# A change to a kernel

A Trainium2 kernel in raw Bass. Each change is traced through the code before it is run; then its result is given, and at the end why.

## The inputs

From the reference program:

~~~python
kernel_name = 'mk_seq_preln_d2_jaxref_r4_0a4b6d'
~~~

The reference program's inputs, by name, type and shape:

~~~text
L0_attn_x: float32 [16, 512, 256]
L0_attn_w_qkv: float32 [256, 3072]
L0_attn_w_out: float32 [1024, 256]
L0_attn_ln_g: float32 [256]
L0_attn_ln_b: float32 [256]
L0_attn_mem_beta: float32 [1, 16, 1, 1]
L0_ffn_gate_w: float32 [8, 256]
L0_ffn_correction_bias: float32 [8]
L0_ffn_Wg: float32 [8, 256, 128]
L0_ffn_Wu: float32 [8, 256, 128]
L0_ffn_Wd: float32 [8, 128, 256]
L0_ffn_Wg_s: float32 [256, 128]
L0_ffn_Wu_s: float32 [256, 128]
L0_ffn_Wd_s: float32 [128, 256]
L1_attn_ln1_g: float32 [256]
L1_attn_ln1_b: float32 [256]
L1_attn_WQ: float32 [256, 256]
L1_attn_bQ: float32 [256]
L1_attn_WK: float32 [256, 256]
L1_attn_bK: float32 [256]
L1_attn_WV: float32 [256, 256]
L1_attn_bV: float32 [256]
L1_attn_WO: float32 [256, 256]
L1_attn_bO: float32 [256]
L1_attn_Wg: float32 [256, 256]
L1_attn_bg: float32 [256]
L1_attn_A: float32 [64]
L1_attn_Bw: float32 [256, 64]
L1_attn_Cw: float32 [64, 256]
L1_attn_ln2_g: float32 [256]
L1_attn_ln2_b: float32 [256]
L1_attn_W1: float32 [256, 1024]
L1_attn_b1: float32 [1024]
L1_attn_W2: float32 [1024, 256]
L1_attn_b2: float32 [256]
L1_ffn_gate_w: float32 [8, 256]
L1_ffn_w_gate: float32 [8, 128, 256]
L1_ffn_w_up: float32 [8, 128, 256]
L1_ffn_w_down: float32 [8, 256, 128]
~~~

## The kernel

This version passes the check below. Parts that the changes do not touch are left out, as marked.

~~~python
# ... lines 1 to 9 stand in the diff
P = 128
D = 256
DC = D // P
SEQ = 512
T = SEQ // P
NSEQ = 16
EPS = 1e-5
class Order:
    def __init__(self, eng, sem):
        self.eng, self.sem, self.n, self.base, self.per = eng, sem, 0, 0, 0
    def link(self, ins):
        ins.then_inc(self.sem, 1)
        self.n += 1
        self.eng.wait_ge(self.sem, self.base + self.n)
    def step(self, it):
        if isinstance(it, int) and it == 0:
            self.start = self.n
        elif not self.per:
            self.per = self.n
        if self.per:
            self.base = self.start + it * self.per
        else:
            self.base = self.start
        self.n = 0
# ... lines 34 to 45 left out
def three(nc, out, w, x, start, stop, **options):
    nc.tensor.matmul(out, w[0], x[0], start=start, stop=False, **options)
    nc.tensor.matmul(out, w[1], x[0], start=False, stop=False, **options)
    return nc.tensor.matmul(out, w[0], x[1], start=False, stop=stop, **options)
def moe_phase(nc, name, src, dst, wg_d, wu_d, wd_d, gate_d, bias_d, lower_d, half_d, ident_d, shared):
    E = wg_d.shape[1]
    E0 = 1 if shared else 0
    NE = E - E0
# ... lines 54 to 57 left out
    src_v = src.rearrange("(n t p) d -> n p t d", t=T, p=P)
    dst_v = dst.rearrange("(n t p) d -> n p t d", t=T, p=P)
    with ExitStack() as ctx:
        def sb(nm, shape, dt=F32):
            return ctx.enter_context(nc.sbuf_tensor(f"{name}_{nm}", shape, dt))
        def ps(nm, shape):
            return ctx.enter_context(nc.psum_tensor(f"{name}_{nm}", shape, F32))
        def sem(nm):
            return ctx.enter_context(nc.semaphore(f"{name}_{nm}"))
        wgu_raw = sb("wgu_raw", [P, 2, E * DC * P])
        wd_raw = sb("wd_raw", [P, E * D])
        gate = sb("gate", [P, DC, NE])
# ... lines 70 to 73 left out
        bias = sb("bias", [P, NE])
        lower = sb("lower", [P, NE, NE])
        half = sb("half", [P, T])
        eps = sb("eps", [P, T])
        ident = sb("ident", [P, P])
        x_in = sb("x_in", [P, 2, T, D])
        acc = sb("acc", [P, T, D])
        xn = sb("xn", [P, T, D])
        xT = sb("xT", [P, DC, SEQ])
        xT_hi = sb("xT_hi", [P, 2, DC, SEQ], F32R)
        xT_lo = sb("xT_lo", [P, 2, DC, SEQ], F32R)
        stats = sb("stats", [P, T, 6])
        mv = sb("mv", [P, T, 2])
        var = sb("var", [P, T])
        rstd = sb("rstd", [P, T])
        carrier = sb("carrier", [P, 1])
        s_sb = sb("s_sb", [P, 2, SEQ])
        h_sb = sb("h_sb", [P, 2, SEQ])
        h_hi = sb("h_hi", [P, 2, SEQ], F32R)
        h_lo = sb("h_lo", [P, 2, SEQ], F32R)
        score = sb("score", [P, T, NE])
        score_c = sb("score_c", [P, T, NE])
        top = sb("top", [P, T])
        rw = sb("rw", [P, T])
# ... lines 98 to 101 left out
        total = sb("total", [P, T])
        cw = sb("cw", [P, 2, T, NE])
        xT_ps = ps("xT_ps", [P, DC, SEQ])
        gu_ps = ps("gu_ps", [P, 2, 2, SEQ])
        y_ps = ps("y_ps", [P, T, D])
        logits = xT_ps[:, 0, 0:T * NE].rearrange("p (t e) -> p t e", e=NE)
        loaded = sem("loaded")
        split = sem("split")
        x_loaded = sem("x_loaded")
        var_ready = sem("var_ready")
        rstd_ready = sem("rstd_ready")
        xn_ready = sem("xn_ready")
        xT_in_psum = sem("xT_in_psum")
        xT_ready = sem("xT_ready")
        hi_ready = sem("hi_ready")
        lo_ready = sem("lo_ready")
        logits_ready = sem("logits_ready")
        top_ready = sem("top_ready")
        sig_ready = sem("sig_ready")
        routed = sem("routed")
        gu_ready = sem("gu_ready")
        silu_ready = sem("silu_ready")
        h_ready = sem("h_ready")
        hhi_ready = sem("hhi_ready")
        hlo_ready = sem("hlo_ready")
        y_ready = sem("y_ready")
        acc_done = sem("acc_done")
        stored = sem("stored")
        dve_order = sem("dve_order")
        pool_order = sem("pool_order")
        LOADS = 8 if shared else 7
        def slot(par, e):
            return (par * E + e) % 2
        block = ctx.enter_context(nc.Block())
        @block.sync
        def _(sp):
            sp.dma_start(x_in[:, 0], src_v[0]).then_inc(x_loaded, 16)
            sp.dma_start(wgu_raw[:, 0, :], wg_d.rearrange("p e c i -> p (e c i)")).then_inc(loaded, 16)
            sp.dma_start(wgu_raw[:, 1, :], wu_d.rearrange("p e c i -> p (e c i)")).then_inc(loaded, 16)
            sp.dma_start(wd_raw[:], wd_d.rearrange("p e d -> p (e d)")).then_inc(loaded, 16)
            sp.dma_start(gate[:], gate_d).then_inc(loaded, 16)
            sp.dma_start(lower[:], lower_d).then_inc(loaded, 16)
            sp.dma_start(half[:], half_d).then_inc(loaded, 16)
            sp.dma_start(ident[:], ident_d).then_inc(loaded, 16)
            if shared:
                sp.dma_start(bias[:], bias_d).then_inc(loaded, 16)
            def body(it, par):
                if not last_step(it):
                    sp.wait_ge(var_ready, it + 1)
                    if not first_step(it):
                        sp.wait_ge(acc_done, (it - 1) * T * E + T)
                    sp.dma_start(x_in[:, 1 - par], sequence(src_v, it + 1)).then_inc(x_loaded, 16)
                sp.wait_ge(acc_done, (it + 1) * T * E)
                sp.dma_start(sequence(dst_v, it), acc[:]).then_inc(stored, 16)
            steps(sp, body)
            sp.wait_ge(stored, 16 * NSEQ)
        @block.gpsimd
        def _(pool):
            order = Order(pool, pool_order)
            pool.wait_ge(loaded, 16 * LOADS)
            order.link(nc.gpsimd.memset(eps[:], EPS))
            def body(it, par):
                order.step(it)
                pool.wait_ge(var_ready, it + 1)
                order.link(nc.gpsimd.tensor_tensor(var[:], mv[:, :, 1], eps[:], ALU.add))
                nc.gpsimd.tensor_tensor(rstd[:], var[:], half[:], ALU.pow).then_inc(rstd_ready, 1)
            steps(pool, body)
        @block.scalar
        def _(act):
            def evacuate(it, k):
                act.wait_ge(xT_in_psum, it * NT + k + 1)
                if k:
                    act.wait_ge(logits_ready, it + 1)
                elif not first_step(it):
                    act.wait_ge(lo_ready, it)
                nc.scalar.copy(xT[:], xT_ps[:]).then_inc(xT_ready, 1)
            def scores(it):
                if shared:
                    act.wait_ge(logits_ready, it + 1)
                    if not first_step(it):
                        act.wait_ge(routed, it)
                    nc.scalar.activation(score[:], logits, ACT.Sigmoid).then_inc(sig_ready, 1)
                else:
                    act.wait_ge(top_ready, it + 1)
                    nc.scalar.activation(rw[:], top[:], ACT.Sigmoid).then_inc(sig_ready, 1)
            def hi_copy(it, par):
                act.wait_ge(xT_ready, (it + 1) * NT)
                if not (isinstance(it, int) and it < 2):
                    act.wait_ge(gu_ready, (it - 1) * E)
                nc.scalar.copy(xT_hi[:, par], xT[:]).then_inc(hi_ready, 1)
            def silu(it, par, e):
                k = slot(par, e)
                act.wait_ge(gu_ready, it * E + e + 1)
                if not (first_step(it) and e < 2):
                    act.wait_ge(h_ready, it * E + e - 1)
                nc.scalar.activation(s_sb[:, k, :], gu_ps[:, k, 0, :], ACT.Silu).then_inc(silu_ready, 1)
            def h_hi_copy(it, par, e):
                k = slot(par, e)
                act.wait_ge(h_ready, it * E + e + 1)
                if not (first_step(it) and e < 2):
                    act.wait_ge(y_ready, (it * E + e - 1) * YB)
                nc.scalar.copy(h_hi[:, k, :], h_sb[:, k, :]).then_inc(hhi_ready, 1)
            act.wait_ge(loaded, 16 * LOADS)
            nc.scalar.copy(wgu_hi[:], wgu_raw[:])
            nc.scalar.copy(wd_hi[:].rearrange("p e d -> p (e d)"), wd_raw[:]).then_inc(split, 1)
# ... lines 207 to 230 left out
        def _(dve):
            order = Order(dve, dve_order)
            link = order.link
            nc.vector.memset(carrier[:], 0.0)
            def stats_of(it, par):
                dve.wait_ge(x_loaded, (it + 1) * 16)
                for t in range(T):
                    last = nc.vector.bn_stats(stats[:, t, :], x_in[:, par, t, :])
                link(last)
                nc.vector.memset(carrier[:], 0.0)
                for t in range(T):
                    last = nc.vector.bn_aggr(mv[:, t, :], stats[:, t, :])
                last.then_inc(var_ready, 1)
            def normalise(it, par):
                dve.wait_ge(rstd_ready, it + 1)
                if not first_step(it):
                    dve.wait_ge(xT_in_psum, it * NT)
                for t in range(T):
                    last = nc.vector.tensor_scalar(xn[:, t, :], x_in[:, par, t, :], mv[:, t, 0:1], rstd[:, t:t + 1], ALU.subtract, ALU.mult)
                last.then_inc(xn_ready, 1)
# ... lines 251 to 274 left out
            def weights_top4(it, par):
# ... lines 276 to 279 left out
                nc.vector.scalar_tensor_tensor(cw[:, par], cw[:, par], 2.5, total[:].unsqueeze(2).to_broadcast([P, T, NE]), ALU.mult, ALU.mult).then_inc(routed, 1)
            def best_logit(it):
                dve.wait_ge(logits_ready, it + 1)
# ... lines 283 to 286 left out
            def scale(it):
# ... lines 288 to 295 left out
            def times_up(it, par, e):
                k = slot(par, e)
                dve.wait_ge(silu_ready, it * E + e + 1)
                if not (first_step(it) and e < 2):
                    dve.wait_ge(hhi_ready, it * E + e - 1)
                    dve.wait_ge(hlo_ready, it * E + e - 1)
                nc.vector.tensor_tensor(h_sb[:, k, :], s_sb[:, k, :], gu_ps[:, k, 1, :], ALU.mult).then_inc(h_ready, 1)
# ... lines 303 to 308 left out
            def accumulate(it, par, e):
# ... lines 310 to 371 left out
        def _(pe):
            wgu = [w[:].rearrange("p u (e c i) -> p u e c i", e=E, c=DC) for w in (wgu_hi, wgu_lo)]
# ... lines 374 to 385 left out
            def router(it):
                pe.wait_ge(xT_ready, it * NT + 1)
                for t in range(T):
                    for c in range(DC):
                        last = nc.tensor.matmul(logits[:, t, :], xT[:, c, t * P:(t + 1) * P], gate[:, c, :], start=(c == 0), stop=(c == DC - 1))
                last.then_inc(logits_ready, 1)
            def gate_up(it, par, e):
# ... lines 393 to 401 left out
            def down(it, par, e):
# ... lines 403 to 437 left out
SEGS = SEQ // SEG
# ... lines 439 to 448 left out
def attn0_phase(nc, x, out, wqk_d, wv_d, wo_d, lng_d, lnb_d, beta_rows_d, beta_heads_d, cos_d, sin_d, mask_d, sel_d, selbc_d, eps4_d, half_d, ident_d):
    x_v = x.rearrange("(n t p) d -> n p t d", t=T, p=P)
    out_v = out.rearrange("(n t p) d -> n p t d", t=T, p=P)
    sems = []
    with ExitStack() as ctx:
        def sb(nm, shape, dt=F32, c=ctx):
            return c.enter_context(nc.sbuf_tensor(f"a_{nm}", shape, dt))
        def ps(nm, shape):
            return ctx.enter_context(nc.psum_tensor(f"a_{nm}", shape, F32))
        def sem(nm):
            sems.append(nc.alloc_semaphore(f"a_{nm}"))
            return sems[-1]
# ... lines 461 to 463 left out
        wqk = [sb(f"wqk_{h}", [P, 2, PAIRS, DC, P], F32R) for h in ("hi", "lo")]
        wv = [sb(f"wv_{h}", [P, DC, HEADS * DH], F32R) for h in ("hi", "lo")]
        wo = [sb(f"wo_{h}", [P, PAIRS, D], F32R) for h in ("hi", "lo")]
        selbc = sb("selbc", [8, 2, P], F32R)
        loaded = sem("loaded")
        hi_split = sem("hi_split")
        lo_split = sem("lo_split")
        with ExitStack() as c1:
# ... lines 472 to 475 left out
            block = c1.enter_context(nc.Block())
# ... lines 477 to 479 left out
            def _(sp):
                sp.dma_start(wqk_raw[:], wqk_d).then_inc(loaded, 16)
                sp.dma_start(wv_raw[:], wv_d).then_inc(loaded, 16)
                sp.dma_start(wo_raw[:], wo_d).then_inc(loaded, 16)
                sp.dma_start(selbc_raw[:], selbc_d).then_inc(loaded, 16)
            @block.scalar
            def _(act):
                act.wait_ge(loaded, 64)
                for hi, lo, raw in flat:
                    nc.scalar.copy(hi, raw).then_inc(hi_split, 1)
            @block.vector
            def _(dve):
                dve.wait_ge(loaded, 64)
                nc.vector.tensor_copy(selbc[:].rearrange("k a p -> k (a p)"), selbc_raw[:])
                for n, (hi, lo, raw) in enumerate(flat):
                    dve.wait_ge(hi_split, n + 1)
                    nc.vector.tensor_tensor(lo, raw, hi.bitcast(F32), ALU.subtract).then_inc(lo_split, 1)
# ... lines 497 to 503 left out
        sel = sb("sel", [P, 2, 4])
        eps4 = sb("eps4", [4, 1])
        half = sb("half", [P, T])
        eps = sb("eps", [P, T])
        ident = sb("ident", [P, P])
        ones = sb("ones", [P, SEGS])
        carrier = sb("carrier", [P, 1])
# ... lines 511 to 513 left out
        xT = sb("xT", [P, DC, SEQ])
        xT_hi = sb("xT_hi", [P, DC, SEQ], F32R)
        xT_lo = sb("xT_lo", [P, DC, SEQ], F32R)
        stats = sb("stats", [P, T, 6])
        mv = sb("mv", [P, T, 2])
        lnt = sb("lnt", [P, 4, T])
        rstd = sb("rstd", [P, T])
# ... lines 521 to 553 left out
        y_ps = ps("y_ps", [P, SEQ])
# ... lines 555 to 558 left out
        var_ready = sem("var_ready")
        rstd_ready = sem("rstd_ready")
        xn_ready = sem("xn_ready")
        xT_in_psum = sem("xT_in_psum")
        xT_ready = sem("xT_ready")
# ... lines 564 to 597 left out
        y_ready = sem("y_ready")
        acc_done = sem("acc_done")
        stored = sem("stored")
        dve_order = sem("dve_order")
        pool_order = sem("pool_order")
# ... lines 603 to 605 left out
        block = ctx.enter_context(nc.Block())
# ... lines 607 to 838 left out
            def normalise(it, g, j, Y):
                dve.wait_ge(bc_ready, Y + 1)
                after(dve, y_ready, buffers_free(j, Y))
                nc.vector.tensor_tensor(sqn[:, g, j], sT[:, 0], a_ps[:], ALU.mult)
                nc.vector.tensor_tensor(skn[:, g, j], sT[:, 1], b_ps[:], ALU.mult).then_inc(norm_done, 1)
# ... lines 844 to 1074 left out
def attn1_phase(nc, x, out, wqk_d, wvg_d, bw_d, cw_d, wo_d, w1_d, w2_d, spread_d, cols_d, rows_d, b1_d, a_d, window_d, half_d, ident_d):
    x_v = x.rearrange("(n t p) d -> n p t d", t=T, p=P)
    out_v = out.rearrange("(n t p) d -> n p t d", t=T, p=P)
    with ExitStack() as ctx:
        def sb(nm, shape, dt=F32, c=ctx):
            return c.enter_context(nc.sbuf_tensor(f"c_{nm}", shape, dt))
        def ps(nm, shape):
            return ctx.enter_context(nc.psum_tensor(f"c_{nm}", shape, F32))
        def sem(nm):
            return ctx.enter_context(nc.semaphore(f"c_{nm}"))
        def halves(nm, shape):
            return [sb(f"{nm}_{h}", shape, F32R) for h in ("hi", "lo")]
# ... lines 1087 to 1094 left out
        loaded = sem("loaded")
# ... lines 1096 to 1105 left out
            def _(sp):
                sp.dma_start(spread_raw[:], spread_d).then_inc(loaded, 16)
                for hi, lo, raw, src in parts:
                    sp.dma_start(raw[:], src).then_inc(loaded, 16)
            @block.scalar
            def _(act):
                act.wait_ge(loaded, 16 * (len(parts) + 1))
                nc.scalar.copy(spread[:].rearrange("p a b m -> p (a b m)"), spread_raw[:])
                for hi, lo, raw, src in parts:
                    nc.scalar.copy(hi, raw[:]).then_inc(hi_split, 1)
            @block.vector
            def _(dve):
                for n, (hi, lo, raw, src) in enumerate(parts):
                    dve.wait_ge(hi_split, n + 1)
                    nc.vector.tensor_tensor(lo, raw[:], hi.bitcast(F32), ALU.subtract).then_inc(lo_split, 1)
        cols = sb("cols", [P, 12])
        rows = sb("rows", [P, 4, D])
        b1 = sb("b1", [P, MF])
        a = sb("a", [P, 1])
        half = sb("half", [P, T])
        eps = sb("eps", [P, T])
        ident = sb("ident", [P, P])
# ... lines 1128 to 1130 left out
        carrier = sb("carrier", [P, 1])
        table = sb("table", [P, 1])
# ... lines 1133 to 1135 left out
        xb = sb("xb", [P, T, D])
        stats = sb("stats", [P, T, 6])
        mv = sb("mv", [P, T, 2])
# ... lines 1139 to 1145 left out
        gate = sb("gate", [P, T, D])
# ... lines 1147 to 1172 left out
        y_ps = s_ps[:].rearrange("p s h k -> p (s h) k")
        const_in = sem("const_in")
        const_ready = sem("const_ready")
        x_loaded = sem("x_loaded")
        var_ready = sem("var_ready")
        rstd_ready = sem("rstd_ready")
        hn_ready = sem("hn_ready")
        hT_in_psum = sem("hT_in_psum")
        hT_ready = sem("hT_ready")
        hhi_ready = sem("hhi_ready")
        hlo_ready = sem("hlo_ready")
# ... lines 1184 to 1224 left out
        y_in_psum = sem("y_in_psum")
        result_ready = sem("result_ready")
        stored = sem("stored")
        dve_order = sem("dve_order")
        pool_order = sem("pool_order")
        CONSTS = 7
        block = ctx.enter_context(nc.Block())
# ... lines 1232 to 1247 left out
            def load(it):
                sp.wait_ge(hn_ready, it)
                sp.wait_ge(xb_ready, it)
                sp.dma_start(x_in[:], sequence(x_v, it)).then_inc(x_loaded, 16)
# ... lines 1252 to 1259 left out
        def _(pool):
            order = Order(pool, pool_order)
# ... lines 1262 to 1264 left out
            def inverse_deviations(it):
                pool.wait_ge(var_ready, it + 1)
                order.link(nc.gpsimd.tensor_tensor(lnt[:, 0], mv[:, :, 1], eps[:], ALU.add))
                order.link(nc.gpsimd.tensor_tensor(lnt[:, 1], lnt[:, 0], half[:], ALU.pow))
                order.link(nc.gpsimd.tensor_tensor(lnt[:, 2], lnt[:, 1], lnt[:, 1], ALU.mult))
                order.link(nc.gpsimd.tensor_tensor(lnt[:, 0], lnt[:, 2], mv[:, :, 1], ALU.mult))
                order.link(nc.gpsimd.tensor_tensor(lnt[:, 2], lnt[:, 0], eps[:], ALU.add))
                order.link(nc.gpsimd.tensor_tensor(lnt[:, 3], lnt[:, 2], half[:], ALU.pow))
                nc.gpsimd.tensor_tensor(lnt[:, 4], lnt[:, 1], lnt[:, 3], ALU.mult).then_inc(rstd_ready, 1)
# ... lines 1274 to 1289 left out
            def normalise(it, n):
                i = n // PAIRS1
                pool.wait_ge(inv_ready, it * NS + n + 1)
                p = prob[:, n % 4, :, keys_of(i)]
                nc.gpsimd.tensor_tensor(p, p, inv[:, n % 4].unsqueeze(2).to_broadcast([P, 2, KB])[:, :, keys_of(i)], ALU.mult).then_inc(norm_ready, 1)
# ... lines 1295 to 1328 left out
        def _(act):
            act.wait_ge(const_in, 16 * CONSTS)
            act.wait_ge(const_ready, 1)
            def h_hi(it, c):
                act.wait_ge(hT_ready, it * DC + c + 1)
                after(act, in_in_psum, it)
                nc.scalar.copy(hT_hl[0][:, c], hT[:, c]).then_inc(hhi_ready, 1)
# ... lines 1336 to 1429 left out
        def _(dve):
            order = Order(dve, dve_order)
# ... lines 1432 to 1457 left out
            def h_lo(it, c):
                dve.wait_ge(hhi_ready, it * DC + c + 1)
                nc.vector.tensor_tensor(hT_hl[1][:, c], hT[:, c], hT_hl[0][:, c].bitcast(F32), ALU.subtract).then_inc(hlo_ready, 1)
# ... lines 1461 to 1492 left out
            def ao_lo(it, t):
                dve.wait_ge(aohi_ready, it * T + t + 1)
                nc.vector.tensor_tensor(aoT_hl[1][:], oT[t], aoT_hl[0][:].bitcast(F32), ALU.subtract).then_inc(aolo_ready, 1)
# ... lines 1496 to 1500 left out
            def gate_scale(it):
                dve.wait_ge(gate_ready, it + 1)
                nc.vector.tensor_scalar(gate[:], gate[:], 1.0, 0.5, ALU.add, ALU.mult).then_inc(gate_done, 1)
# ... lines 1504 to 1514 left out
            def h2_lo(it, c):
                dve.wait_ge(h2hi_ready, it * DC + c + 1)
                nc.vector.tensor_tensor(h2T_hl[1][:, c], h2T[:, c], h2T_hl[0][:, c].bitcast(F32), ALU.subtract).then_inc(h2lo_ready, 1)
            def ff_lo(it, m):
                dve.wait_ge(ffhi_ready, it * MF + m + 1)
                nc.vector.tensor_tensor(ff_hl[1][:, m % 2], ff[:, m % 2], ff_hl[0][:, m % 2].bitcast(F32), ALU.subtract).then_inc(fflo_ready, 1)
            def result_of(it, t):
                if t == 0:
                    dve.wait_ge(y_in_psum, (it + 1) * MF)
                    dve.wait_ge(res_ready, (it + 1) * T)
                nc.vector.tensor_tensor(res[:, t], y_ps[:, t], res[:, t], ALU.add).then_inc(result_ready, 1)
# ... lines 1526 to 1594 left out
        def _(pe):
# ... lines 1596 to 1603 left out
            def h_transposes(it, c):
                if c == 0:
                    pe.wait_ge(hn_ready, it + 1)
                    after(pe, k4_ready, it * PAIRS1)
                else:
                    pe.wait_ge(hT_ready, it * DC + c)
                transpose_chunk(hn, ab_ps[:, 1], c).then_inc(hT_in_psum, 1)
# ... lines 1611 to 1614 left out
            def queries_keys(it, a, m):
                if a:
                    pe.wait_ge(qlo_ready, it * 2 * DC + (2 - m))
                elif m:
                    pe.wait_ge(hlo_ready, (it + 1) * DC)
# ... lines 1620 to 1705 left out
            def mlp1(it, m):
                if m == 0:
                    pe.wait_ge(h2lo_ready, (it + 1) * DC)
                if m < 2:
                    pe.wait_ge(vg_ready, (it + 2) * T if not last_step(it) else NSEQ * T)
# ... lines 1711 to 1713 left out
            def mlp2(it, m):
# ... lines 1715 to 1720 left out
                last.then_inc(y_in_psum, 1)
# ... lines 1722 to 1728 left out
            def body(it):
                spread_qk(it, 0)
                spread_qk(it, 1)
                for n in range(NS + LAG_P):
# ... lines 1733 to 1741 left out
                        mix(it, (n - 17) // 8)
                    if n in (27, 30) and not last_step(it):
                        h_transposes(it + 1, (n - 27) // 3)
                if not last_step(it):
                    queries_keys(it + 1, 0, 1)
                mix(it, T - 1)
                if not last_step(it):
                    queries_keys(it + 1, 0, 0)
                    queries_keys(it + 1, 1, 1)
                    queries_keys(it + 1, 1, 0)
                    values_gates(it + 1, 0)
                    values_gates(it + 1, 1)
                    values_gates(it + 1, 2)
                h2_transposes(it)
                if not last_step(it):
                    values_gates(it + 1, 3)
                    state_input(it + 1)
                mlp1(it, 0)
                mlp1(it, 1)
                for m in range(MF):
                    mlp2(it, m)
# ... lines 1763 to 1774 stand in the diff
def experts_by_chunks(w):
    import numpy as np
    return np.reshape(w, (w.shape[0], DC, P, P)).transpose(2, 0, 1, 3)
def common_tables():
    import numpy as np
    return dict(half_d=np.full((P, T), -0.5, np.float32), ident_d=np.eye(P, dtype=np.float32))
def attn0_layout(w_qkv, w_out, ln_g, ln_b, mem_beta):
    import numpy as np
    f32 = np.float32
    inner = HEADS * DH
    evens_first = np.concatenate([np.arange(0, DH, 2), np.arange(1, DH, 2)])
    qk = w_qkv[:, :2 * inner].reshape(DC, P, 2, PAIRS, 2, DH)[..., evens_first].transpose(1, 2, 3, 0, 4, 5).reshape(P, -1)
    beta = mem_beta.reshape(PAIRS, 2)
    freqs = (f32(10000.0) ** (-np.arange(0, DH, 2, dtype=f32) / f32(DH))).astype(f32)
    angles = (np.arange(SEQ, dtype=f32)[None, :] * freqs[:, None]).astype(f32)
    sines = np.sin(angles).astype(f32)
    part = np.arange(P)
    head = part // DH
    sel = np.zeros((P, 2, 4), f32)
    selbc = np.zeros((8, 2, P), f32)
    for a in range(2):
        sel[part, a, 2 * a + head] = 1
        for half in range(2):
            selbc[4 * half + 2 * a + head, a, part] = 1
    return dict(
        wqk_d=qk, wv_d=by_chunks(w_qkv[:, 2 * inner:]), wo_d=w_out.reshape(PAIRS, P, D).transpose(1, 0, 2).reshape(P, -1),
        lng_d=ln_g.reshape(DC, P).T, lnb_d=ln_b.reshape(DC, P).T,
        beta_rows_d=np.repeat(beta.T, SEQ // 16, axis=0), beta_heads_d=np.broadcast_to(beta.reshape(1, HEADS), (P, HEADS)),
        cos_d=np.tile(np.cos(angles), (4, 1)).astype(f32), sin_d=np.concatenate([-sines, sines, -sines, sines]),
        mask_d=np.where(np.arange(SEG)[None, :] <= part[:, None] % SEG, 0, -1e30).astype(f32),
        sel_d=sel, selbc_d=selbc.reshape(8, -1), eps4_d=np.array([[1e-6], [1e-6], [0], [0]], f32), **common_tables())
def ffn0_layout(gate_w, correction_bias, Wg, Wu, Wd, Wg_s, Wu_s, Wd_s):
    import numpy as np
    E = gate_w.shape[0]
    wg, wu, wd = (np.concatenate([s[None], w]) for s, w in ((Wg_s, Wg), (Wu_s, Wu), (Wd_s, Wd)))
# ... lines 1810 to 1817 stand in the diff
    lower = np.arange(E)[None, :] < np.arange(E)[:, None]
    return dict(gate_d=by_chunks(gate_w.T).reshape(P, DC, E), lower_d=np.broadcast_to(lower.astype(np.float32), (P, E, E)))
def attn1_layout(ln1_g, ln1_b, WQ, bQ, WK, bK, WV, bV, WO, bO, Wg, bg, A, Bw, Cw, ln2_g, ln2_b, W1, b1, W2, b2):
    import numpy as np
    f32 = np.float32
    by_feature = lambda a: a.reshape(DC, P).T
    spread = np.zeros((P, 4, 4, P), f32)
    p = np.arange(P)
    quarter, s, d = p // (2 * DH1), p // DH1 % 2, p % DH1
    for r in range(4):
        m = s * 4 * DH1 + r * DH1 + d
        spread[p, quarter, r % 2, m] = DH1 ** -0.5
        spread[p, quarter, 2 + r // 2, m] = 1
    wo = np.pad(WO.reshape(H1, DH1, D), ((0, 0), (0, ROWS - DH1), (0, 0)))
    q, k = np.arange(P)[:, None], np.arange(P)[None, :]
    window = np.concatenate([np.where(k > q, 0, -1e30), np.where(k <= q, 0, -1e30)], 1).astype(f32)
    return dict(
        wqk_d=by_chunks(np.concatenate([WQ, WK], 1)), wvg_d=by_chunks(np.concatenate([WV, Wg], 1)),
        bw_d=by_chunks(np.concatenate([Bw, Bw], 1)), cw_d=np.concatenate([Cw, Cw]), wo_d=wo.reshape(OC, P, D).transpose(1, 0, 2).reshape(P, -1), spread_d=spread.reshape(P, -1), w1_d=by_chunks(W1),
        w2_d=W2.reshape(MF, P, D).transpose(1, 0, 2).reshape(P, -1),
        cols_d=np.concatenate([by_feature(ln1_g), by_feature(ln1_b), by_feature(bQ), by_feature(bK), by_feature(ln2_g), by_feature(ln2_b)], 1),
        rows_d=np.broadcast_to(np.stack([bV, bg, bO, b2]), (P, 4, D)), b1_d=b1.reshape(MF, P).T, a_d=np.concatenate([A, A])[:, None],
        window_d=window, **common_tables())
def kernel(**inputs):
# ... lines 1842 to 1852 left out
    def feed(name, a):
        feeds[name] = np.ascontiguousarray(a)
        return nc.dram_tensor(name, feeds[name].shape, mybir.dt.from_np(feeds[name].dtype), kind="ExternalInput").ap()
# ... lines 1856 to 1859 left out
    result = run_bass_kernel_spmd(nc, [feeds], core_ids=[0])
    return result.results[0]["out_0_dram"].reshape(x.shape)
~~~

## The check

Each version is built for the chip and then run in the instruction-level simulator with its race detector on. The run must end, and the outputs must be finite and agree with the reference within bounds. A version can fail by a data race, a semaphore race, a deadlock, NaN or inf, wrong values, a read of memory that it has not written, or a refusal by the build. The simulator fills memory that was never written with NaN and refuses most reads of bytes that still belong to an earlier tile.

## Change 1, to the kernel above

~~~diff
--- before.py
+++ after.py
@@ -1,9 +1,11 @@
+import itertools
 from contextlib import ExitStack
 import concourse.bass as bass
 from concourse import mybir
 F32 = mybir.dt.float32
 F32R = mybir.dt.float32r
 BF16 = mybir.dt.bfloat16
+I32 = mybir.dt.int32
 ALU = mybir.AluOpType
 ACT = mybir.ActivationFunctionType
 AX = mybir.AxisListType
@@ -1763,12 +1765,431 @@
                     if m + 2 < MF:
                         mlp1(it, m + 2)
             bodies(pe, body)
+class Signal:
+    def __init__(self, sem, count, at=lambda i: True, step=1):
+        self.sem, self.step, self.seen = sem, step, {}
+        self.total = list(itertools.accumulate(step if at(i) else 0 for i in range(count)))
+    def wait(self, eng, i):
+        value = self.total[min(i, len(self.total) - 1)] if i >= 0 else 0
+        if value > self.seen.get(eng, 0):
+            self.seen[eng] = value
+            eng.wait_ge(self.sem, value)
+    def by(self, ins, step=None):
+        ins.then_inc(self.sem, step or self.step)
+NE1 = 8
+ROW = D + 4
+SCALE_COL, SHIFT_COL, ID_COL = D, D + 1, D + 2
+def top1_phase(nc, src, dst, wgu_d, wd_d, gate_d, ident_d, half_d, tri_d, table_d):
+    N = NSEQ * SEQ
+    CAP = N
+    REGIONS = NE1 * CAP
+    NB = NSEQ * T + NE1 - 1
+    RING = 4
+    src_v = src.rearrange("(n t p) d -> n p t d", t=T, p=P)
+    sorted_rows = nc.dram_tensor("sorted_rows", [REGIONS + P, ROW], F32, kind="Internal").ap()
+    with ExitStack() as ctx:
+        def sb(nm, shape, dt=F32):
+            return ctx.enter_context(nc.sbuf_tensor(f"d_{nm}", shape, dt))
+        def ps(nm, shape):
+            return ctx.enter_context(nc.psum_tensor(f"d_{nm}", shape, F32))
+        def sem(nm):
+            return ctx.enter_context(nc.semaphore(f"d_{nm}"))
+        wgu_raw = sb("wgu_raw", [P, DC * NE1 * D])
+        wd_raw = sb("wd_raw", [P, NE1 * D])
+        wgu = [sb(f"wgu_{h}", [P, DC, NE1 * D], F32R) for h in ("hi", "lo")]
+        wd = [sb(f"wd_{h}", [P, NE1 * D], F32R) for h in ("hi", "lo")]
+        gate = sb("gate", [P, DC, NE1])
+        ident = sb("ident", [P, P])
+        half = sb("half", [P, T])
+        tri = sb("tri", [P, P])
+        TABLE = 2 * NE1 + NSEQ * T + NB + NSEQ * T + 1
+        table = sb("table", [P, TABLE])
+        cuts = list(itertools.accumulate([0, NE1, NE1, NSEQ * T, NB, NSEQ * T, 1]))
+        falling, region_base, ids, block_no, fills, row_no = (table[:, a:b] for a, b in zip(cuts, cuts[1:]))
+        ones = sb("ones", [P, P])
+        eps = sb("eps", [P, T])
+        carrier = sb("carrier", [P, 1])
+        blank = sb("blank", [P, ROW])
+        rows = sb("rows", [P, RING, T, ROW])
+        xn = sb("xn", [P, T, D])
+        xT = sb("xT", [P, DC, SEQ])
+        stats = sb("stats", [P, T, 6])
+        mv = sb("mv", [P, 2, T, 2])
+        var = sb("var", [P, T])
+        rstd = sb("rstd", [P, 2, T])
+        shift = sb("shift", [P, T])
+        score = sb("score", [P, T, NE1])
+        top = sb("top", [P, T])
+        rw = sb("rw", [P, T])
+        marks = sb("marks", [P, T, NE1])
+        best = sb("best", [P, T])
+        sel = sb("sel", [P, 2, T, NE1])
+        fill = sb("fill", [P, T + 1, NE1])
+        place = sb("place", [P, T, NE1])
+        spot = sb("spot", [P, T])
+        index = sb("index", [P, RING, T], I32)
+        count = sb("count", [P, NE1])
+        over = sb("over", [P, NE1, NSEQ * T])
+        blocks = sb("blocks", [P, NE1])
+        ends = sb("ends", [P, NE1])
+        beyond = sb("beyond", [P, NB, NE1])
+        which = sb("which", [P, NB])
+        first = sb("first", [P, NB])
+        which_i = sb("which_i", [P, NB], I32)
+        first_i = sb("first_i", [P, NB], I32)
+        rest = sb("rest", [P, NE1])
+        rest_i = sb("rest_i", [P, NE1], I32)
+        xb = sb("xb", [P, 4, ROW])
+        xs = sb("xs", [P, 2, D])
+        xs_hl = [sb(f"xsT_{h}", [P, 2, D], F32R) for h in ("hi", "lo")]
+        act_g = sb("act_g", [P, 2, P])
+        h_tok = sb("h_tok", [P, 2, P])
+        h_hl = [sb(f"h_{h}", [P, 2, P], F32R) for h in ("hi", "lo")]
+        y = sb("y", [P, 4, D])
+        out_i = sb("out_i", [P, 4, 1], I32)
+        xT_ps = ps("xT_ps", [P, DC, SEQ])
+        gu_ps = ps("gu_ps", [P, 2, 512])
+        hT_ps = ps("hT_ps", [P, 2, 512])
+        y_ps = ps("y_ps", [P, 2, 512])
+        logits = [gu_ps[:, k, 0:T * NE1].rearrange("p (t e) -> p t e", e=NE1) for k in range(2)]
+        before = [hT_ps[:, k, 0:T * NE1].rearrange("p (t e) -> p t e", e=NE1) for k in range(2)]
+        totals = [y_ps[:, k, 0:T * NE1].rearrange("p (t e) -> p t e", e=NE1) for k in range(2)]
+        def seq_signal(nm, step=1):
+            return Signal(sem(nm), NSEQ, step=step)
+        def block_signal(nm, step=1):
+            return Signal(sem(nm), NB, step=step)
+        loaded = sem("loaded")
+        split = sem("split")
+        ready = sem("ready")
+        blanked = sem("blanked")
+        planned = sem("planned")
+        x_loaded = seq_signal("x_loaded", 16)
+        var_ready = seq_signal("var_ready")
+        rstd_ready = seq_signal("rstd_ready")
+        xn_ready = seq_signal("xn_ready")
+        xT_in_psum = seq_signal("xT_in_psum")
+        xT_ready = seq_signal("xT_ready")
+        logits_ready = seq_signal("logits_ready")
+        top_ready = seq_signal("top_ready")
+        rw_ready = seq_signal("rw_ready")
+        sel_ready = seq_signal("sel_ready")
+        counted = seq_signal("counted")
+        placed = seq_signal("placed")
+        scattered = seq_signal("scattered", 16 * T)
+        rest_blanked = sem("rest_blanked")
+        xb_loaded = block_signal("xb_loaded", 16)
+        xs_ready = block_signal("xs_ready")
+        xs_in_psum = block_signal("xs_in_psum")
+        xshi_ready = block_signal("xshi_ready")
+        xslo_ready = block_signal("xslo_ready")
+        gu_ready = block_signal("gu_ready")
+        silu_ready = block_signal("silu_ready")
+        h_ready = block_signal("h_ready")
+        hT_in_psum = block_signal("hT_in_psum")
+        hhi_ready = block_signal("hhi_ready")
+        hlo_ready = block_signal("hlo_ready")
+        y_in_psum = block_signal("y_in_psum")
+        y_ready = block_signal("y_ready")
+        stored = block_signal("stored", 16)
+        dve_order = sem("dve_order")
+        pool_order = sem("pool_order")
+        LOADS = 7
+        block = ctx.enter_context(nc.Block())
+        @block.sync
+        def _(sp):
+            def load(s):
+                scattered.wait(sp, s - RING)
+                x_loaded.by(sp.dma_start(rows[:, s % RING, :, 0:D], src_v[s]))
+            load(0)
+            for dst_, src_ in ((gate[:], gate_d), (ident[:], ident_d), (half[:], half_d), (tri[:], tri_d), (table[:], table_d), (wgu_raw[:], wgu_d), (wd_raw[:], wd_d)):
+                sp.dma_start(dst_, src_).then_inc(loaded, 16)
+            for s in range(1, min(RING, NSEQ)):
+                x_loaded.wait(sp, s - 1)
+                load(s)
+            sp.wait_ge(ready, 1)
+            sp.dma_start(sorted_rows[REGIONS:REGIONS + P], blank[:]).then_inc(blanked, 16)
+            for s in range(RING, NSEQ):
+                load(s)
+            sp.wait_ge(planned, 1)
+            sp.wait_ge(blanked, 16)
+            sp.wait_ge(rest_blanked, 16 * NE1)
+            scattered.wait(sp, NSEQ - 1)
+            for k in range(NB):
+                y_ready.wait(sp, k - 4)
+                xb_loaded.wait(sp, k - 1)
+                at = sp.value_load(first_i[0:1, k:k + 1], min_val=0, max_val=REGIONS)
+                xb_loaded.by(sp.dma_start(xb[:, k % 4], sorted_rows[bass.ds(at, P)]))
+            stored.wait(sp, NB - 1)
+        @block.gpsimd
+        def _(pool):
+            order = Order(pool, pool_order)
+            link = order.link
+            link(nc.gpsimd.memset(eps[:], EPS))
+            pool.wait_ge(loaded, 16 * LOADS)
+            def inverse_deviations(s):
+                var_ready.wait(pool, s)
+                link(nc.gpsimd.tensor_tensor(var[:], mv[:, s % 2, :, 1], eps[:], ALU.add))
+                placed.wait(pool, s - 2)
+                link(nc.gpsimd.tensor_tensor(rstd[:, s % 2], var[:], half[:], ALU.pow))
+                xn_ready.wait(pool, s - 1)
+                link(nc.gpsimd.tensor_tensor(shift[:], mv[:, s % 2, :, 0], rstd[:, s % 2], ALU.mult))
+                rstd_ready.by(nc.gpsimd.tensor_scalar(shift[:], shift[:], -1.0, None, ALU.mult))
+            def scatter(s):
+                placed.wait(pool, s)
+                for t in range(T):
+                    scattered.by(nc.gpsimd.indirect_dma_start(
+                        out=sorted_rows[:, :], out_offset=bass.IndirectOffsetOnAxis(ap=index[:, s % RING, t:t + 1], axis=0),
+                        in_=rows[:, s % RING, t, :], in_offset=None, bounds_check=REGIONS - 1, oob_is_err=False), 16)
+            inverse_deviations(0)
+            for s in range(NSEQ):
+                if s + 1 < NSEQ:
+                    inverse_deviations(s + 1)
+                if s:
+                    scatter(s - 1)
+            scatter(NSEQ - 1)
+            pool.wait_ge(planned, 1)
+            for e in range(NE1):
+                nc.gpsimd.indirect_dma_start(
+                    out=sorted_rows[:, :], out_offset=bass.IndirectOffsetOnAxis(ap=rest_i[:, e:e + 1], axis=0),
+                    in_=blank[:, :], in_offset=None, bounds_check=(e + 1) * CAP - 1, oob_is_err=False).then_inc(rest_blanked, 16)
+            for k in range(NB):
+                y_ready.wait(pool, k)
+                stored.by(nc.gpsimd.indirect_dma_start(
+                    out=dst[:, :], out_offset=bass.IndirectOffsetOnAxis(ap=out_i[:, k % 4, :], axis=0),
+                    in_=y[:, k % 4, :], in_offset=None, bounds_check=N - 1, oob_is_err=False))
+        @block.scalar
+        def _(act):
+            def normalise(s):
+                rstd_ready.wait(act, s)
+                xT_in_psum.wait(act, s - 1)
+                for t in range(T):
+                    ins = nc.scalar.activation(xn[:, t], rows[:, s % RING, t, 0:D], ACT.Identity, scale=rstd[:, s % 2, t:t + 1], bias=shift[:, t:t + 1])
+                xn_ready.by(ins)
+            def xT_copy(s):
+                xT_in_psum.wait(act, s)
+                logits_ready.wait(act, s - 1)
+                xT_ready.by(nc.scalar.copy(xT[:], xT_ps[:]))
+            def weights(s):
+                top_ready.wait(act, s)
+                placed.wait(act, s - 1)
+                rw_ready.by(nc.scalar.activation(rw[:], top[:], ACT.Sigmoid))
+            normalise(0)
+            for s in range(NSEQ):
+                xT_copy(s)
+                if s + 1 < NSEQ:
+                    normalise(s + 1)
+                weights(s)
+                if s == 1:
+                    act.wait_ge(loaded, 16 * LOADS)
+                    nc.scalar.copy(wgu[0][:].rearrange("p c i -> p (c i)"), wgu_raw[:])
+                    nc.scalar.copy(wd[0][:], wd_raw[:]).then_inc(split, 1)
+            def scaled(k):
+                xb_loaded.wait(act, k)
+                xs_in_psum.wait(act, k - 2)
+                xs_ready.by(nc.scalar.activation(xs[:, k % 2], xb[:, k % 4, 0:D], ACT.Identity, scale=xb[:, k % 4, SCALE_COL:SCALE_COL + 1], bias=xb[:, k % 4, SHIFT_COL:SHIFT_COL + 1]))
+            def xs_hi(k):
+                xs_in_psum.wait(act, k)
+                gu_ready.wait(act, k - 2)
+                xshi_ready.by(nc.scalar.copy(xs_hl[0][:, k % 2], xT_ps[:, k % 2, 0:D]))
+            def silu(k):
+                gu_ready.wait(act, k)
+                h_ready.wait(act, k - 2)
+                silu_ready.by(nc.scalar.activation(act_g[:, k % 2], gu_ps[:, k % 2, 0:P], ACT.Silu))
+            def h_hi(k):
+                hT_in_psum.wait(act, k)
+                y_in_psum.wait(act, k - 2)
+                hhi_ready.by(nc.scalar.copy(h_hl[0][:, k % 2], hT_ps[:, k % 2, 0:P]))
+            for k in range(NB + 3):
+                if k < NB:
+                    scaled(k)
+                if 1 <= k < NB + 1:
+                    xs_hi(k - 1)
+                if 2 <= k < NB + 2:
+                    silu(k - 2)
+                if k >= 3:
+                    h_hi(k - 3)
+        @block.vector
+        def _(dve):
+            order = Order(dve, dve_order)
+            link = order.link
+            nc.vector.memset(carrier[:], 0.0)
+            nc.vector.memset(ones[:], 1.0)
+            link(nc.vector.memset(blank[:], 0.0))
+            nc.vector.memset(blank[:, ID_COL:ID_COL + 1], float(N)).then_inc(ready, 1)
+            def stats_of(s):
+                x_loaded.wait(dve, s)
+                rstd_ready.wait(dve, s - 1)
+                for t in range(T):
+                    ins = nc.vector.bn_stats(stats[:, t], rows[:, s % RING, t, 0:D])
+                link(ins)
+                nc.vector.memset(carrier[:], 0.0)
+                for t in range(T):
+                    ins = nc.vector.bn_aggr(mv[:, s % 2, t], stats[:, t])
+                var_ready.by(ins)
+            def choose(s):
+                logits_ready.wait(dve, s)
+                each = lambda a: a[:].unsqueeze(2).to_broadcast([P, T, NE1])
+                link(nc.vector.tensor_copy(score[:], logits[s % 2]))
+                rw_ready.wait(dve, s - 1)
+                ins = nc.vector.tensor_reduce(top[:], score[:], AX.X, ALU.max)
+                top_ready.by(ins)
+                top_ready.wait(dve, s)
+                link(nc.vector.tensor_tensor(marks[:], score[:], each(top), ALU.is_equal))
+                link(nc.vector.tensor_tensor(marks[:], marks[:], falling.unsqueeze(1).to_broadcast([P, T, NE1]), ALU.mult))
+                link(nc.vector.tensor_reduce(best[:], marks[:], AX.X, ALU.max))
+                counted.wait(dve, s - 2)
+                sel_ready.by(nc.vector.tensor_tensor(sel[:, s % 2], marks[:], each(best), ALU.is_equal))
+            def find_place(s):
+                counted.wait(dve, s)
+                rw_ready.wait(dve, s)
+                scattered.wait(dve, s - RING)
+                r, m, a = rows[:, s % RING], mv[:, s % 2], rstd[:, s % 2]
+                nc.vector.tensor_copy(r[:, :, ID_COL], ids[:, s * T:(s + 1) * T])
+                nc.vector.tensor_tensor(r[:, :, SCALE_COL], a, rw[:], ALU.mult)
+                if s:
+                    nc.vector.tensor_copy(fill[:, 0], fill[:, T])
+                for t in range(T):
+                    order.link(nc.vector.tensor_tensor(fill[:, t + 1], fill[:, t], totals[s % 2][:, t], ALU.add))
+                nc.vector.scalar_tensor_tensor(r[:, :, SHIFT_COL], m[:, :, 0], -1.0, r[:, :, SCALE_COL], ALU.mult, ALU.mult)
+                link(nc.vector.tensor_tensor(place[:], before[s % 2], fill[:, 0:T], ALU.add))
+                link(nc.vector.tensor_tensor(place[:], place[:], sel[:, s % 2], ALU.mult))
+                link(nc.vector.tensor_reduce(spot[:], place[:], AX.X, ALU.add))
+                placed.by(nc.vector.tensor_copy(index[:, s % RING], spot[:]))
+            def plan():
+                link(nc.vector.tensor_tensor(count[:], fill[:, T], region_base, ALU.subtract))
+                nc.vector.tensor_scalar(rest[:], fill[:, T], row_no, None, ALU.add)
+                link(nc.vector.tensor_tensor(over[:], count[:].unsqueeze(2).to_broadcast([P, NE1, NSEQ * T]), fills.unsqueeze(1).to_broadcast([P, NE1, NSEQ * T]), ALU.is_gt))
+                nc.vector.tensor_copy(rest_i[:], rest[:])
+                link(nc.vector.tensor_reduce(blocks[:], over[:], AX.X, ALU.add))
+                link(nc.vector.tensor_tensor_scan(ends[:], ones[:, 0:NE1], blocks[:], 0.0, ALU.mult, ALU.add))
+                link(nc.vector.tensor_tensor(beyond[:], block_no.unsqueeze(2).to_broadcast([P, NB, NE1]), ends[:].unsqueeze(1).to_broadcast([P, NB, NE1]), ALU.is_ge))
+                link(nc.vector.tensor_reduce(which[:], beyond[:], AX.X, ALU.add))
+                link(nc.vector.tensor_scalar(which[:], which[:], float(NE1 - 1), float(D), ALU.min, ALU.mult))
+                nc.vector.tensor_copy(which_i[:], which[:])
+                link(nc.vector.tensor_scalar(blocks[:], blocks[:], float(-P), float(CAP), ALU.mult, ALU.add))
+                link(nc.vector.tensor_tensor(beyond[:], beyond[:], blocks[:].unsqueeze(1).to_broadcast([P, NB, NE1]), ALU.mult))
+                link(nc.vector.tensor_reduce(first[:], beyond[:], AX.X, ALU.add))
+                link(nc.vector.scalar_tensor_tensor(first[:], block_no, float(P), first[:], ALU.mult, ALU.add))
+                link(nc.vector.tensor_scalar(first[:], first[:], float(REGIONS), None, ALU.min))
+                nc.vector.tensor_copy(first_i[:], first[:]).then_inc(planned, 1)
+            def low_halves():
+                dve.wait_ge(split, 1)
+                nc.vector.tensor_tensor(wgu[1][:].rearrange("p c i -> p (c i)"), wgu_raw[:], wgu[0][:].bitcast(F32).rearrange("p c i -> p (c i)"), ALU.subtract)
+                nc.vector.tensor_tensor(wd[1][:], wd_raw[:], wd[0][:].bitcast(F32), ALU.subtract).then_inc(split, 1)
+            stats_of(0)
+            dve.wait_ge(loaded, 16 * LOADS)
+            link(nc.vector.tensor_copy(fill[:, 0], region_base))
+            for s in range(NSEQ):
+                if s + 1 < NSEQ:
+                    stats_of(s + 1)
+                if s:
+                    find_place(s - 1)
+                choose(s)
+                if s == 2:
+                    low_halves()
+            find_place(NSEQ - 1)
+            plan()
+            def xs_lo(k):
+                xshi_ready.wait(dve, k)
+                gu_ready.wait(dve, k - 2)
+                xslo_ready.by(nc.vector.tensor_tensor(xs_hl[1][:, k % 2], xT_ps[:, k % 2, 0:D], xs_hl[0][:, k % 2].bitcast(F32), ALU.subtract))
+            def times_up(k):
+                silu_ready.wait(dve, k)
+                hT_in_psum.wait(dve, k - 2)
+                h_ready.by(nc.vector.tensor_tensor(h_tok[:, k % 2], act_g[:, k % 2], gu_ps[:, k % 2, P:2 * P], ALU.mult))
+            def h_lo(k):
+                hhi_ready.wait(dve, k)
+                y_in_psum.wait(dve, k - 2)
+                hlo_ready.by(nc.vector.tensor_tensor(h_hl[1][:, k % 2], hT_ps[:, k % 2, 0:P], h_hl[0][:, k % 2].bitcast(F32), ALU.subtract))
+            def result(k):
+                y_in_psum.wait(dve, k)
+                stored.wait(dve, k - 4)
+                nc.vector.tensor_copy(out_i[:, k % 4], xb[:, k % 4, ID_COL:ID_COL + 1])
+                y_ready.by(nc.vector.tensor_tensor(y[:, k % 4], y_ps[:, k % 2, 0:D], xb[:, k % 4, 0:D], ALU.add))
+            for k in range(NB + 4):
+                if 1 <= k < NB + 1:
+                    xs_lo(k - 1)
+                if 2 <= k < NB + 2:
+                    times_up(k - 2)
+                if 3 <= k < NB + 3:
+                    h_lo(k - 3)
+                if k >= 4:
+                    result(k - 4)
+        @block.tensor
+        def _(pe):
+            pe.wait_ge(loaded, 16 * LOADS)
+            pe.wait_ge(ready, 1)
+            def transposes(s):
+                xn_ready.wait(pe, s)
+                xT_ready.wait(pe, s - 1)
+                for t in range(T):
+                    for c in range(DC):
+                        ins = nc.tensor.transpose(xT_ps[:, c, t * P:(t + 1) * P], xn[:, t, c * P:(c + 1) * P], ident[:])
+                xT_in_psum.by(ins)
+            def router(s):
+                xT_ready.wait(pe, s)
+                sel_ready.wait(pe, s - 2)
+                for t in range(T):
+                    for c in range(DC):
+                        ins = nc.tensor.matmul(logits[s % 2][:, t], xT[:, c, t * P:(t + 1) * P], gate[:, c], start=(c == 0), stop=(c == DC - 1))
+                logits_ready.by(ins)
+            def counts(s):
+                sel_ready.wait(pe, s)
+                placed.wait(pe, s - 2)
+                chosen = sel[:, s % 2].rearrange("p t e -> p (t e)")
+                nc.tensor.matmul(hT_ps[:, s % 2, 0:T * NE1], tri[:], chosen, start=True, stop=True)
+                counted.by(nc.tensor.matmul(y_ps[:, s % 2, 0:T * NE1], ones[:], chosen, start=True, stop=True))
+            transposes(0)
+            for s in range(NSEQ):
+                router(s)
+                if s + 1 < NSEQ:
+                    transposes(s + 1)
+                counts(s)
+            pe.wait_ge(split, 2)
+            pe.wait_ge(planned, 1)
+            def block_transposes(k):
+                xs_ready.wait(pe, k)
+                xshi_ready.wait(pe, k - 2)
+                xslo_ready.wait(pe, k - 2)
+                for c in range(DC):
+                    ins = nc.tensor.transpose(xT_ps[:, k % 2, c * P:(c + 1) * P], xs[:, k % 2, c * P:(c + 1) * P], ident[:])
+                xs_in_psum.by(ins)
+            def expert(k):
+                return pe.value_load(which_i[0:1, k:k + 1], min_val=0, max_val=(NE1 - 1) * D)
+            def gate_up(k, at):
+                xshi_ready.wait(pe, k)
+                xslo_ready.wait(pe, k)
+                h_ready.wait(pe, k - 2)
+                for c in range(DC):
+                    ins = three(nc, gu_ps[:, k % 2, 0:2 * P], [h[:, k % 2, c * P:(c + 1) * P] for h in xs_hl], [w[:, c, bass.ds(at, D)] for w in wgu], c == 0, c == DC - 1)
+                gu_ready.by(ins)
+            def h_transposes(k):
+                h_ready.wait(pe, k)
+                hhi_ready.wait(pe, k - 2)
+                hlo_ready.wait(pe, k - 2)
+                hT_in_psum.by(nc.tensor.transpose(hT_ps[:, k % 2, 0:P], h_tok[:, k % 2], ident[:]))
+            def down(k, at):
+                hhi_ready.wait(pe, k)
+                hlo_ready.wait(pe, k)
+                y_ready.wait(pe, k - 2)
+                y_in_psum.by(three(nc, y_ps[:, k % 2, 0:D], [h[:, k % 2] for h in h_hl], [w[:, bass.ds(at, D)] for w in wd], True, True))
+            at = {}
+            for k in range(NB + 3):
+                if k < NB:
+                    block_transposes(k)
+                if 1 <= k < NB + 1:
+                    at[k - 1] = expert(k - 1)
+                    gate_up(k - 1, at[k - 1])
+                if 2 <= k < NB + 2:
+                    h_transposes(k - 2)
+                if k >= 3:
+                    down(k - 3, at[k - 3])
 def network(nc, x, attn0, ffn0, attn1, ffn1, out):
     between = [nc.dram_tensor(f"after_{name}", [NSEQ * SEQ, D], F32, kind="Internal").ap() for name in ("attn0", "ffn0", "attn1")]
     attn0_phase(nc, x, between[0], **attn0)
     moe_phase(nc, "b", between[0], between[1], shared=True, **ffn0)
     attn1_phase(nc, between[1], between[2], **attn1)
-    moe_phase(nc, "d", between[2], out, shared=False, bias_d=None, **ffn1)
+    top1_phase(nc, between[2], out, **ffn1)
 def by_chunks(w):
     import numpy as np
     return np.reshape(w, (DC, P, -1)).transpose(1, 0, 2).reshape(P, -1)
@@ -1810,8 +2231,16 @@
     return dict(wg_d=experts_by_chunks(wg), wu_d=experts_by_chunks(wu), wd_d=wd.transpose(1, 0, 2),
                 bias_d=np.broadcast_to(correction_bias, (P, E)), **router_layout(gate_w), **common_tables())
 def ffn1_layout(gate_w, w_gate, w_up, w_down):
-    wg, wu, wd = (w.transpose(0, 2, 1) for w in (w_gate, w_up, w_down))
-    return dict(wg_d=experts_by_chunks(wg), wu_d=experts_by_chunks(wu), wd_d=wd.transpose(1, 0, 2), **router_layout(gate_w), **common_tables())
+    import numpy as np
+    f32 = np.float32
+    wgu = np.concatenate([w_gate, w_up], 1).transpose(2, 0, 1).reshape(DC, P, NE1, D).transpose(1, 0, 2, 3).reshape(P, -1)
+    tiles = NSEQ * T
+    one = lambda a: np.broadcast_to(np.asarray(a, f32)[None, :], (P, len(a)))
+    table = np.concatenate([
+        one(np.arange(NE1, 0, -1)), one(np.arange(NE1) * (NSEQ * SEQ)), np.arange(tiles)[None, :] * P + np.arange(P)[:, None],
+        one(np.arange(tiles + NE1 - 1)), one(np.arange(tiles) * P), np.arange(P)[:, None]], 1).astype(f32)
+    return dict(wgu_d=wgu, wd_d=w_down.transpose(2, 0, 1).reshape(P, -1), gate_d=by_chunks(gate_w.T).reshape(P, DC, NE1),
+                tri_d=np.triu(np.ones((P, P), f32), 1), table_d=table, **common_tables())
 def router_layout(gate_w):
     import numpy as np
     E = gate_w.shape[0]
~~~

### Trace

1. Hunks in order.
 - Imports: adds `itertools` and `I32`.
 - `Signal`: running totals per semaphore, and a wait that skips a value its engine has already waited for.
 - `top1_phase`: SBUF `d_*`, PSUM `xT_ps`, `gu_ps`, `hT_ps`, `y_ps`, DRAM `sorted_rows`, about 35 semaphores, two-slot `mv`, `rstd` and `sel`, four-slot `rows`, `index`, `xb`, `y` and `out_i`.
 - `network`: the last `moe_phase` becomes `top1_phase`.
 - `ffn1_layout`: new feeds `wgu_d`, `tri_d`, `table_d`, with `wd_d` flattened, replacing the router layout.

2. Space. PSUM: four tensors of 2 x 512 fp32 are 4 KiB each, 16 KiB in all, which is exactly eight banks. SBUF: raw weights 16384 + 8192, split weights twice that, `rows` 16640, `xb` 4160, `xn`, `xT` and `y` 4096 each, the rest small. That is near 115 KiB, far below the limit.

3. Layout of the tables. `TABLE` = 16 + 64 + 71 + 64 + 1 = 216, and the concatenation is 8 + 8 + 64 + 71 + 64 + 1 = 216. Weights become (D, E, 256), and `wgu` is indexed by `which * D`, matching `float(D)` in `plan`. The largest offset is 7 x 256, plus 256 = 2048 columns. The shapes close.

4. Are rows of `sorted_rows` read before being written? Each region holds its tokens from `e * CAP`; `rest_i` = fill + p blanks the next 128, cut by `bounds_check=(e + 1) * CAP - 1`. A partial block therefore ends inside blanked rows. Blocks past the last expert get `first` clipped to `REGIONS`, whose P rows `sp` blanks. The loader waits for `blanked`, `rest_blanked` 128 and `scattered` before reading. Closed. Blank ids are N, dropped by `bounds_check=N - 1`.

5. Could the sequence loop deadlock? At DVE trip s=1, `stats_of(2)` needs `rstd_ready` 2, from Pool's deviations of 1, which need `var_ready` 2 (already given) and `xn_ready` 1 from the first `normalise`. `find_place(0)` needs `counted` 1; PE gives it after `transposes(1)`, which needs `xn_ready` 2. At s=4, `load(5)` needs scatter 1, issued in Pool trip 2. At s=15 no new statistics are requested. The chain advances; no cycle appears.

6. PSUM reuse in the block loop. PE writes bank k % 2 of `xT_ps` after `xshi_ready` and `xslo_ready` of k-2. `xs_lo(k)` reads after `xshi_ready`, so ACT and DVE do not share the bank at once. `gu_ps` is reused after `h_ready` k-2, `hT_ps` after both halves, `y_ps` after `y_ready` k-2. At the change of loops, PE waits for `planned`, which follows every DVE read of `logits`, `before` and `totals`. Closed.

7. Two-slot buffers of the routing loop: which values does the late reader find? Pool's `rstd[:, s % 2]` is guarded by `placed.wait(pool, s - 2)`. `sel` is guarded by `counted.wait(dve, s - 2)`. For `mv`, the writer is `nc.vector.bn_aggr(mv[:, s % 2, t], stats[:, t])`, guarded by `rstd_ready.wait(dve, s - 1)`, which covers Pool's reads only.

8. There is a second reader: `find_place` takes `r, m, a = rows[:, s % RING], mv[:, s % 2], rstd[:, s % 2]` and forms SHIFT_COL from `m[:, :, 0]`. DVE's order is `stats_of(s + 1)`, then `find_place(s - 1)`, then `choose(s)`. By hand:
 - s=0: `stats_of(1)` fills slot 1; slot 0 holds sequence 0 from the prologue.
 - s=1: `stats_of(2)` fills slot 0, then `find_place(0)` reads slot 0.
 - s=2: `stats_of(3)` fills slot 1, then `find_place(1)` reads slot 1.
 - s=8: `stats_of(9)` fills slot 1, then `find_place(7)` reads slot 1.
 - s=15: no statistics follow, so `find_place(14)` and the final `find_place(15)` read their own slots.
 Sequences 0 to 13 thus take the mean of sequence s+2.

9. Could this be a race rather than a definite order? Between the aggregate and the read stand four linked `fill` additions, each followed by a wait on `dve_order`, so the new mean has landed. The read is ordered, and of the wrong sequence. `var_ready` being given does not restore the old bytes.

10. Does the wrong mean matter? `scaled` computes `xb * SCALE_COL + SHIFT_COL`, with SCALE_COL = rstd x weight of the proper sequence and SHIFT_COL = -(mean of s+2) x SCALE_COL. Every expert input of 14 of 16 sequences is offset by the difference of two unrelated tokens' means over the deviation, times the weight. The router uses Pool's own `shift`, taken from the right mean, so routing stays right. The offset is finite and feeds gate, up and SiLU before the residual is added.

11. Shared DMA semaphores. From s=4, `load(s)` waits only for scatter s-4, so `load(5)` may be in flight beside `load(4)` on `x_loaded`. Similarly several stores share `stored`, with DVE waiting for k-4. The Trainium skill's DMA page says a threshold can be filled by a later transfer's early engine completions, so this could be flagged as a semaphore race. Loading `xb` does take `xb_loaded.wait(sp, k - 1)` first. Whether the checker treats transfers of one queue as ordered for this purpose is not settled by the printed lines.

12. Remaining places. `top_ready.wait(dve, s)` follows its own increment, so it merely orders the reduction before its reader. `split` rises to 1 by ACT and to 2 by DVE, in order. GpSimd touches SBUF and DRAM only. The `xb` slot is reloaded after `y_ready` k-4, which follows all its readers.

13. Weighing: the stale-mean fault holds on every schedule and gives finite, incorrect expert inputs for 14 sequences. The shared DMA counts are a possible earlier stop, less certain. The expected outcome is a run that ends with values off the reference.

Verdict before the run: it gives wrong values (chance of passing: 6 in 100).

### Result

The version read memory that it had not written, or went out of bounds.

~~~text
RuntimeError: Attempt to read data for sbuf tensor d_rows (id: 192) accessed memory that's potentially conflicting with
  - c_x_in (line 1082, 
~~~

## Trying a fix

The message, cut after "line 1082,", says a read of `d_rows` touches bytes still counted as `c_x_in`'s; 192 is the id of `d_rows`. `ROW = D + 4` makes columns 0 to 259. `load` writes 0:D, `find_place` 256, 257 and 258. Nothing writes 259, yet `scatter` sends `rows[:, s % RING, t, :]`. The width must equal what is written: `ROW = D + 3` suffices without an added write. Hidden faults are mended too: the stale `mv` of steps 7 and 8; the unlinked `fill[:, 0]` copy; unordered increments on `x_loaded`, `scattered`, `stored`; and a cycle: `scaled(4)` waits for load 4, that for `result(0)`, behind `xs_lo(3)`, which waits for `xs_hi(3)`, behind `scaled(4)`.

~~~diff
--- before.py
+++ after.py
@@ -1778,5 +1778,5 @@
         ins.then_inc(self.sem, step or self.step)
 NE1 = 8
-ROW = D + 4
+ROW = D + 3
 SCALE_COL, SHIFT_COL, ID_COL = D, D + 1, D + 2
 def top1_phase(nc, src, dst, wgu_d, wd_d, gate_d, ident_d, half_d, tri_d, table_d):
@@ -1815,5 +1815,5 @@
         xT = sb("xT", [P, DC, SEQ])
         stats = sb("stats", [P, T, 6])
-        mv = sb("mv", [P, 2, T, 2])
+        mv = sb("mv", [P, 3, T, 2])
         var = sb("var", [P, T])
         rstd = sb("rstd", [P, 2, T])
@@ -1899,4 +1899,5 @@
         def _(sp):
             def load(s):
+                x_loaded.wait(sp, s - 1)
                 scattered.wait(sp, s - RING)
                 x_loaded.by(sp.dma_start(rows[:, s % RING, :, 0:D], src_v[s]))
@@ -1929,11 +1930,12 @@
             def inverse_deviations(s):
                 var_ready.wait(pool, s)
-                link(nc.gpsimd.tensor_tensor(var[:], mv[:, s % 2, :, 1], eps[:], ALU.add))
+                link(nc.gpsimd.tensor_tensor(var[:], mv[:, s % 3, :, 1], eps[:], ALU.add))
                 placed.wait(pool, s - 2)
                 link(nc.gpsimd.tensor_tensor(rstd[:, s % 2], var[:], half[:], ALU.pow))
                 xn_ready.wait(pool, s - 1)
-                link(nc.gpsimd.tensor_tensor(shift[:], mv[:, s % 2, :, 0], rstd[:, s % 2], ALU.mult))
+                link(nc.gpsimd.tensor_tensor(shift[:], mv[:, s % 3, :, 0], rstd[:, s % 2], ALU.mult))
                 rstd_ready.by(nc.gpsimd.tensor_scalar(shift[:], shift[:], -1.0, None, ALU.mult))
             def scatter(s):
+                scattered.wait(pool, s - 1)
                 placed.wait(pool, s)
                 for t in range(T):
@@ -1954,4 +1956,5 @@
                     in_=blank[:, :], in_offset=None, bounds_check=(e + 1) * CAP - 1, oob_is_err=False).then_inc(rest_blanked, 16)
             for k in range(NB):
+                stored.wait(pool, k - 1)
                 y_ready.wait(pool, k)
                 stored.by(nc.gpsimd.indirect_dma_start(
@@ -2025,5 +2028,5 @@
                 nc.vector.memset(carrier[:], 0.0)
                 for t in range(T):
-                    ins = nc.vector.bn_aggr(mv[:, s % 2, t], stats[:, t])
+                    ins = nc.vector.bn_aggr(mv[:, s % 3, t], stats[:, t])
                 var_ready.by(ins)
             def choose(s):
@@ -2044,9 +2047,9 @@
                 rw_ready.wait(dve, s)
                 scattered.wait(dve, s - RING)
-                r, m, a = rows[:, s % RING], mv[:, s % 2], rstd[:, s % 2]
+                r, m, a = rows[:, s % RING], mv[:, s % 3], rstd[:, s % 2]
                 nc.vector.tensor_copy(r[:, :, ID_COL], ids[:, s * T:(s + 1) * T])
                 nc.vector.tensor_tensor(r[:, :, SCALE_COL], a, rw[:], ALU.mult)
                 if s:
-                    nc.vector.tensor_copy(fill[:, 0], fill[:, T])
+                    link(nc.vector.tensor_copy(fill[:, 0], fill[:, T]))
                 for t in range(T):
                     order.link(nc.vector.tensor_tensor(fill[:, t + 1], fill[:, t], totals[s % 2][:, t], ALU.add))
@@ -2108,4 +2111,6 @@
                 y_ready.by(nc.vector.tensor_tensor(y[:, k % 4], y_ps[:, k % 2, 0:D], xb[:, k % 4, 0:D], ALU.add))
             for k in range(NB + 4):
+                if k >= 4:
+                    result(k - 4)
                 if 1 <= k < NB + 1:
                     xs_lo(k - 1)
@@ -2114,6 +2119,4 @@
                 if 3 <= k < NB + 3:
                     h_lo(k - 3)
-                if k >= 4:
-                    result(k - 4)
         @block.tensor
         def _(pe):
~~~

Every column that `scatter` sends is now written. Three `mv` slots keep sequence s-1 while s+1 is written. Placing `result(k - 4)` first breaks the cycle, since all it needs comes from trip k-1. The added waits name transfers already issued, so they add no cycle. The remaining risk is a race report on `sorted_rows`, whose scattered rows are disjoint only by their indices, or a numerical bound; both seem less likely than a pass. Chance of passing: 72 in 100.

The patched version passed the check.

The pass confirms that a 259-column row removes the refused read; the patched version was not run on a chip. No run tested the three `mv` slots, the linked copy, the earlier `result` or the added waits alone, so no run proves any of them necessary; by the printed code, though, the stale mean and the cycle are certain. Scatter groups can no longer be in flight together, nor can stores; the spare column is given up. The preload's own `x_loaded.wait(sp, s - 1)` is now redundant.

## Why change 1 failed

The deciding rule is the check's own: most reads of bytes that still belong to an earlier tile are refused, a DMA's read of its source as here among them, even when the value read is never used. Before the change, the last phase was `moe_phase`, whose DMA fills a whole half of `x_in`, `x_in[:, 0]` or `x_in[:, 1 - par]`, so its rows have no padding column to leave unwritten.

On a chip this fault should do no harm (not run): the stale column goes to `sorted_rows` and `xb`, but the block loop uses only `xb` columns `0:D`, `SCALE_COL`, `SHIFT_COL` and `ID_COL`. The objection is the checker's alone.

The trace in hindsight. Step 4 asked whether "rows of `sorted_rows`" are read before being written, and closed that by rows only; the columns of the SBUF source were never counted.

Steps 7 to 9 read the code rightly, and the patched version gives `mv` three slots. Step 10 put no bound on the offset, step 13 and the verdict assumed that it exceeds the tolerance, and the run stopped before any output was compared.

Step 5 followed the waits of the sequence loop only; the same walk through the block loop meets the cycle at block 4. Step 13's expectation of a run that ends was therefore false even apart from the refused read. Step 11 left the shared counts open and did not name `scattered`. Where several DMAs raise one semaphore by 16 each, as here, an increment that a wait did not count is safe only if ordered after that wait or after the increments it counted; before the patch, `load(5)` was ordered after neither.

Another place was unvisited: `nc.vector.tensor_copy(fill[:, 0], fill[:, T])` was unlinked before an addition reading `fill[:, 0]`. The Trainium skill's VectorE page says DRAIN does not make such a read safe; the patched version links it.

Step 2's "near 115 KiB" is low; the declared buffers give about 124 KiB, still fitting.

To carry over. When a change packs extra columns into a tile and later moves whole rows by DMA, count every column against its writers, padding included. Follow the waits of each new loop separately. Bound the size of a wrong term before forecasting that a tolerance will catch it.
